# A change to a kernel

A Trainium2 kernel in Tile. Each change is traced through the code before it is run; then its result is given, and at the end why.

## The inputs

From the reference program:

~~~python
kernel_name = 'mk_prb_d2_jaxref_r4_4eaf77'
~~~

The reference program's inputs, by name, type and shape:

~~~text
L0_attn_x: float32 [8, 512, 256]
L0_attn_W_qkv: float32 [256, 768]
L0_attn_b_qkv: float32 [768]
L0_ffn_centroids: float32 [8, 256]
L0_ffn_ln_g: float32 [8, 256]
L0_ffn_ln_b: float32 [8, 256]
L0_ffn_w1: float32 [8, 1024, 256]
L0_ffn_b1: float32 [8, 1024]
L0_ffn_w2: float32 [8, 256, 1024]
L0_ffn_b2: float32 [8, 256]
L1_attn_Wqkv_w: float32 [768, 256]
L1_attn_Wqkv_b: float32 [768]
L1_attn_conv_w: float32 [256, 256, 3]
L1_attn_conv_b: float32 [256]
L1_attn_out_w: float32 [256, 256]
L1_attn_out_b: float32 [256]
L1_ffn_U1: float32 [256, 64]
L1_ffn_V1: float32 [64, 1024]
L1_ffn_b1: float32 [1024]
L1_ffn_U2: float32 [1024, 64]
L1_ffn_V2: float32 [64, 256]
L1_ffn_b2: float32 [256]
~~~

## The kernel

This version passes the check below. Parts that the changes do not touch are left out, as marked.

~~~python
from contextlib import ExitStack
import concourse.bass as bass
import concourse.tile as tile
from concourse import mybir
from concourse.bass import IndirectOffsetOnAxis
from concourse.masks import make_identity, make_upper_triangular
from concourse._compat import with_exitstack
F32 = mybir.dt.float32
BF16 = mybir.dt.bfloat16
I32 = mybir.dt.int32
AF = mybir.ActivationFunctionType
ALU = mybir.AluOpType
AX = mybir.AxisListType
ET = mybir.EngineType
PSUM = bass.MemoryType.PSUM
DRAM = bass.MemoryType.DRAM
P = 128
NB = 8
S = 512
D = 256
NC = S // P
NT = NB * NC
HG = 4
HD = 16
PH = 32
NE = 8
FF = 1024
NFC = FF // P
EPS = 1e-5
NEG = -1e30
TB = 256
NBLK = NB * S // TB + NE - 1
RANK = 64
STEPS = 8
LEAD = STEPS + 2
N_LATE = 4
MOE_PER_STEP = 2.5
LAG = 5
O_W1 = 0
O_W2 = O_W1 + 2 * FF
O_G = O_W2 + NFC * D
O_B = O_G + 2
O_B1 = O_B + 2
O_B2 = O_B1 + NFC
ROW = O_B2 + D
class At:
    def __init__(self, t):
        self.t = t
class Work:
    def __init__(self):
        self.due = []
        self.n = 0
        self.stream = iter(())
        self.gate = 0
        self.room = 0.0
    def add(self, earliest, deadline, cost, fn):
        self.due.append((deadline, self.n, earliest, cost, fn))
        self.n += 1
        self.due.sort(key=lambda d: d[:2])
    def before(self, t):
        while self.due and self.due[0][0] <= t:
            _, _, _, cost, fn = self.due.pop(0)
            self.room -= cost
            fn()
    def fill(self, t, per_step):
        self.room = min(self.room + per_step, 2 * per_step)
        while self.room > 0:
            ready = [d for d in self.due if d[2] <= t]
            if ready and ready[0][0] <= t + 4:
                d = ready[0]
            else:
                cost = next(self.stream, None) if self.gate <= t else None
                if isinstance(cost, At):
                    self.gate = cost.t
                    continue
                if cost is not None:
                    self.room -= cost
                    continue
                if not ready:
                    return
                d = ready[0]
            self.due.remove(d)
            self.room -= d[3]
            d[4]()
    def drain(self):
        while self.due:
            self.due.pop(0)[4]()
        for _ in self.stream:
            pass
@with_exitstack
def block_kernel(ctx: ExitStack, tc: tile.TileContext, x, a0_wqk, a0_bqk, a0_wv, a0_bv, cent, experts,
                 a1_wqk, a1_bqk, a1_wv, a1_bv, conv_w, conv_b, out_w, out_b, u1, v1, f_b1, u2, v2, f_b2, out):
    nc = tc.nc
    ctx.enter_context(tc.manual_schedule(engines={ET.PE, ET.DVE, ET.Activation, ET.Pool}))
    xr = x.rearrange("b (c p) d -> b p c d", p=P)
    outr = out.rearrange("b (c p) d -> b p c d", p=P)
    const = ctx.enter_context(tc.tile_pool(name="const", bufs=1))
    big = ctx.enter_context(tc.tile_pool(name="big", bufs=NB))
    work = ctx.enter_context(tc.tile_pool(name="work", bufs=2))
    small = ctx.enter_context(tc.tile_pool(name="small", bufs=4))
    ps_sc = ctx.enter_context(tc.tile_pool(name="ps_sc", bufs=1, space=PSUM))
    ps_av = ctx.enter_context(tc.tile_pool(name="ps_av", bufs=1, space=PSUM))
    ps_mm = ctx.enter_context(tc.tile_pool(name="ps_mm", bufs=3, space=PSUM))
    dram = ctx.enter_context(tc.tile_pool(name="dram", bufs=1, space=DRAM))
    acc = []
    for b in range(NB):
        a = big.tile([P, NC, D], F32, tag="acc", name=f"acc{b}")
        nc.sync.dma_start(out=a, in_=xr[b])
        acc.append(a)
    ident = const.tile([P, P], F32, name="ident")
    make_identity(nc, ident)
    ident_bf = const.tile([P, P], BF16, name="ident_bf")
    nc.vector.tensor_copy(ident_bf, ident)
    mask_t = const.tile([P, P], BF16, name="mask_t")
    nc.gpsimd.memset(mask_t, 0.0)
    nc.gpsimd.affine_select(
        out=mask_t, in_=mask_t, pattern=[[1, P]], compare_op=ALU.is_ge, fill=NEG, base=0, channel_multiplier=-1
    )
    cmask = const.tile([P, S], F32, name="cmask")
    nc.gpsimd.memset(cmask, 0.0)
    nc.gpsimd.affine_select(
        out=cmask[:, S - P :], in_=cmask[:, S - P :], pattern=[[-1, P]], compare_op=ALU.is_ge, fill=NEG, base=0,
        channel_multiplier=1,
    )
    vbuf = []
    def value_buffer(pool):
        v = pool.tile([P, NC, 16, PH], F32, name=f"v{len(vbuf)}")
        nc.gpsimd.memset(v, 0.0)
        nc.gpsimd.memset(v[:, :, :, HD : HD + 1], 1.0)
        vbuf.append(v)
    for _ in range(2):
        value_buffer(const)
    mbuf = []
    for i in range(2):
        m = const.tile([P, NC, 4, PH], F32, name=f"m{i}")
        nc.gpsimd.memset(m, 0.0)
        mbuf.append(m)
    def mm_tile(name):
        return ps_mm.tile([P, 512], F32, tag="mm", name=name)
    class Norms:
        def __init__(self, pool, bs, nm, twice):
            self.bs, self.nm, self.twice = bs, nm, twice
            n = len(bs) * NC
            self.mv = pool.tile([P, n, 2], F32, name=f"mv{nm}", bufs=1)
            self.rs = pool.tile([P, 2 if twice else 1, n], F32, name=f"rs{nm}", bufs=1)
            self.nm_t = pool.tile([P, n], F32, name=f"nm{nm}", bufs=1)
        def stats(self, i):
            src = acc[self.bs[i]]
            st = small.tile([P, NC, 6], F32, tag="st", name=f"st{self.nm}_{i}")
            for c in range(NC):
                nc.vector.bn_stats(st[:, c, :], src[:, c, :])
                nc.vector.bn_aggr(self.mv[:, i * NC + c, :], st[:, c, :])
        def close(self):
            rs = self.rs
            nc.vector.tensor_scalar(rs[:, 0, :], self.mv[:, :, 1], EPS, None, ALU.add)
            if self.twice:
                nc.vector.tensor_scalar(rs[:, 1, :], self.mv[:, :, 1], 1.0 + EPS, EPS * EPS, ALU.mult, ALU.add)
            nc.scalar.activation(rs, rs, AF.Sqrt)
            nc.vector.reciprocal(rs, rs)
            nc.vector.scalar_tensor_tensor(self.nm_t, self.mv[:, :, 0], -1.0, rs[:, 0, :], ALU.mult, ALU.mult)
        def norm(self, i, dst):
            for c in range(NC):
                n = i * NC + c
                nc.scalar.activation(
                    dst[:, c, :], acc[self.bs[i]][:, c, :], AF.Identity, bias=self.nm_t[:, n : n + 1],
                    scale=self.rs[:, 0, n : n + 1],
                )
    def to_features(src, dst, off, k, nm):
        ps = mm_tile(f"tf{nm}_{k}")
        for c in range(NC):
            nc.tensor.transpose(ps[:, c * P : (c + 1) * P], src[:, c, k * P : (k + 1) * P], ident)
        if k == 0:
            nc.vector.tensor_copy(dst[:, k, off : off + S], ps)
        else:
            nc.scalar.copy(dst[:, k, off : off + S], ps)
    def project(w, col, bias, src, dst, nm, eng):
        ps = mm_tile(f"pj{nm}")
        for k in range(2):
            nc.tensor.matmul(
                ps, lhsT=w[:, k, col : col + P], rhs=src[:, k, :], start=(k == 0), stop=(k == 1)
            )
        if eng == "v":
            nc.vector.tensor_scalar(dst, ps, bias, None, ALU.add)
        else:
            nc.scalar.activation(dst, ps, AF.Identity, bias=bias)
    def values(w, bias, src, dst, h, nm):
        ps = mm_tile(f"vl{nm}_{h}")
        for j in range(2):
            c = 2 * h + j
            for k in range(2):
                nc.tensor.matmul(
                    ps[:, j * D : (j + 1) * D],
                    lhsT=src[:, k, c * P : (c + 1) * P],
                    rhs=w[:, k, :],
                    start=(k == 0),
                    stop=(k == 1),
                )
        for j in range(2):
            nc.vector.tensor_tensor(
                dst[:, 2 * h + j, :, 0:HD],
                ps[:, j * D : (j + 1) * D].rearrange("p (h d) -> p h d", d=HD),
                bias.rearrange("p (h d) -> p h d", d=HD),
                ALU.add,
            )
    n_job = [0]
    class Job:
        def __init__(self, nm, causal, scale, v, g, done):
            self.nm, self.causal, self.scale, self.v, self.g, self.done = nm, causal, scale, v, g, done
            self.q = self.k = None
            self.m = mbuf[n_job[0] % 2]
            n_job[0] += 1
            self.e = {}
            self.av = None
            self.qcs = (0, 3, 2, 1) if causal else (0, 1, 2, 3)
        def scores(self, i):
            qc, pr = self.qcs[i // 2], i % 2
            nk = (qc + 1) * P if self.causal else S
            ps = ps_sc.tile([P, 2, S], F32, tag="mx", name=f"mx{self.nm}_{qc}_{pr}")
            mm = [
                lambda h=h: nc.tensor.matmul(
                    ps[:, h % 2, :nk],
                    lhsT=self.q[h * PH : (h + 1) * PH, qc * P : (qc + 1) * P],
                    rhs=self.k[h * PH : (h + 1) * PH, :nk],
                    start=True,
                    stop=True,
                )
                for h in (2 * pr, 2 * pr + 1)
            ]
            def after():
                if not self.causal:
                    nc.vector.tensor_reduce(
                        self.m[:, qc, 2 * pr : 2 * pr + 2, HD : HD + 1], ps[:, :, :nk], AX.X, ALU.max, negate=True
                    )
                    return
                for h in (2 * pr, 2 * pr + 1):
                    junk = l1.tile([P, S], BF16, tag="junk", name=f"jk{self.nm}_{qc}_{h}")
                    nc.vector.tensor_tensor_reduce(
                        out=junk[:, :nk], in0=ps[:, h % 2, :nk], in1=cmask[:, S - nk :], scale=1.0, scalar=-3e38,
                        op0=ALU.add, op1=ALU.max, accum_out=self.m[:, qc, h, HD : HD + 1],
                    )
            return mm, after
        def shift(self):
            ps = mm_tile(f"mt{self.nm}")
            for qc in range(NC):
                nc.tensor.transpose(
                    ps[:, qc * P : (qc + 1) * P], self.m[:, qc, :, :].rearrange("p h r -> p (h r)"), ident
                )
            nc.vector.tensor_tensor(self.q, self.q, ps, ALU.subtract if self.causal else ALU.add)
        def exps(self, i):
            kc, pr = i // 2, 1 - i % 2
            lo = kc * P if self.causal else 0
            ps = ps_sc.tile([P, 2, S], F32, tag="sc", name=f"sc{self.nm}_{kc}_{pr}")
            mm = [
                lambda h=h: nc.tensor.matmul(
                    ps[:, h % 2, lo:],
                    lhsT=self.k[h * PH : (h + 1) * PH, kc * P : (kc + 1) * P],
                    rhs=self.q[h * PH : (h + 1) * PH, lo:],
                    start=True,
                    stop=not self.causal,
                )
                for h in (2 * pr, 2 * pr + 1)
            ]
            def after():
                if self.causal:
                    for h in range(2):
                        nc.tensor.matmul(
                            ps[:, h, lo : lo + P], lhsT=ident_bf, rhs=mask_t, start=False, stop=True
                        )
                e = work.tile([P, 2, S], F32, tag="e", name=f"e{self.nm}_{kc}_{pr}", bufs=4)
                nc.scalar.activation(e[:, :, lo:], ps[:, :, lo:], AF.Exp, scale=self.scale)
                self.e[kc, pr] = e
            return mm, after
        def attend(self, kc):
            if kc == 0:
                self.av = ps_av.tile([P, S], F32, tag="av", name=f"av{self.nm}")
# ... lines 276 to 285 left out
    def run(jobs, work_of, per_step):
        total = STEPS * len(jobs) + LEAD + 2
        for t in range(total):
            work_of.t = t
            work_of.before(t)
            j, i = divmod(t, STEPS)
            mm, after = [], []
            if j < len(jobs):
                m, a = jobs[j].scores(i)
                mm += m
                after.append(a)
            j2, i2 = divmod(t - LEAD, STEPS)
            if 0 <= j2 < len(jobs):
                m, a = jobs[j2].exps(i2)
                mm += m
                after.append(a)
            for f in mm:
                f()
            for f in after:
                f()
            if i == 0 and 0 < j <= len(jobs):
                jobs[j - 1].shift()
            work_of.fill(t, per_step(t))
            j3, i3 = divmod(t - LEAD - 2, STEPS)
            if 0 <= j3 < len(jobs) and i3 % 2 == 0:
                jobs[j3].attend(i3 // 2)
                if i3 // 2 == NC - 1:
                    jobs[j3].done(jobs[j3], t)
        work_of.drain()
    def second_norm(bs, nm, pause):
        norms = Norms(mid, bs, nm, False)
        fgs = {}
        def gather(b):
            fgs[b] = mid.tile([P, NC, D], F32, tag="fg", name=f"fg{b}", bufs=2)
            for c in range(NC):
                t = b * NC + c
                nc.gpsimd.indirect_dma_start(
                    out=fgs[b][:, c, :],
                    out_offset=None,
                    in_=fs_d[:, :],
                    in_offset=IndirectOffsetOnAxis(ap=pos_i[:, t : t + 1], axis=0),
                )
# ... lines 328 to 339 left out
        for i in range(len(bs) + 1):
            if i < len(bs):
                b = bs[i]
                yns[b] = work.tile([P, NC, D], F32, tag="o", name=f"yn{b}")
                norms.norm(i, yns[b])
                nc.gpsimd.tensor_tensor(acc[b], acc[b], ob_sb.unsqueeze(1).to_broadcast([P, NC, D]), ALU.add)
            if i > 0:
                b = bs[i - 1]
                t = big.tile([P, 2, S], F32, tag="xT", name=f"yT{b}")
# ... lines 349 to 352 left out
    xT = []
    pos_i = const.tile([P, NT], I32, name="pos_i")
    alpha = const.tile([P, NT], F32, name="alpha")
    wrow_i = const.tile([P, NBLK], I32, name="wrow_i")
    hs_d = dram.tile([NBLK * TB, D], F32, name="hs_d")
    fs_d = dram.tile([NBLK * TB, D], F32, name="fs_d")
    xT1 = []
    mids = ExitStack()
    mid = mids.enter_context(tc.tile_pool(name="mid", bufs=1, side="right"))
    u1_sb = mid.tile([P, 2, 2, RANK], F32, name="u1_sb")
    v1_sb = mid.tile([P, FF], F32, name="v1_sb")
    v2_sb = mid.tile([P, D], F32, name="v2_sb")
    fb1_sb = mid.tile([P, NFC], F32, name="fb1_sb")
    u2_sb = mid.tile([P, NFC, RANK], F32, name="u2_sb")
    ob_sb = mid.tile([P, D], F32, name="ob_sb")
    def load_ffn():
        for i in range(2):
            r = slice(i * RANK, (i + 1) * RANK)
            nc.sync.dma_start(out=u1_sb[:, :, i, :], in_=u1)
            nc.sync.dma_start(out=v1_sb[r, :], in_=v1)
            nc.sync.dma_start(out=v2_sb[r, :], in_=v2)
        nc.sync.dma_start(out=fb1_sb, in_=f_b1)
        nc.sync.dma_start(out=u2_sb, in_=u2)
    with ExitStack() as l0:
        w0 = l0.enter_context(tc.tile_pool(name="w0", bufs=1))
        q0 = l0.enter_context(tc.tile_pool(name="q0", bufs=3))
        wqk0 = w0.tile([P, 2, 2 * HG * P], F32, name="wqk0")
        nc.scalar.dma_start(out=wqk0, in_=a0_wqk)
        bqk0 = w0.tile([P, 2 * HG], F32, name="bqk0")
        nc.scalar.dma_start(out=bqk0, in_=a0_bqk)
        wv0 = w0.tile([P, 2, D], F32, name="wv0")
        nc.scalar.dma_start(out=wv0, in_=a0_wv)
        bv0 = w0.tile([P, D], F32, name="bv0")
        nc.scalar.dma_start(out=bv0, in_=a0_bv)
        cent_sb = w0.tile([P, 2, NE], F32, name="cent_sb")
        nc.scalar.dma_start(out=cent_sb, in_=cent)
        later = ExitStack()
        pre = later.enter_context(tc.tile_pool(name="pre", bufs=1))
        aff = pre.tile([P, NT, NE], F32, name="aff")
        zeros = pre.tile([P, 2 * D], F32, name="zeros")
        nc.gpsimd.memset(zeros, 0.0)
        hs_z = hs_d.rearrange("(n p r) d -> n p (r d)", p=P, r=2)
        h0 = []
        def first_norm(norms, i):
            b = norms.bs[i]
            xn = work.tile([P, NC, D], F32, tag="o", name=f"xn{b}")
            norms.norm(i, xn)
            h = pre.tile([P, NC, D], F32, tag="h0", name=f"h0_{b}", bufs=NB)
# ... lines 401 to 409 left out
        def first_features(b, xn):
            t = big.tile([P, 2, S], F32, tag="xT", name=f"xT{b}")
            for k in range(2):
                to_features(xn, t, 0, k, f"a{b}")
            xT.append(t)
# ... lines 415 to 428 left out
        def pt(shape, name, tag=None, bufs=1):
            return pre.tile(shape, F32, name=name, tag=tag or name, bufs=bufs)
# ... lines 431 to 530 left out
        class Block:
            def __init__(self, moe, n):
                self.moe, self.n = moe, n
                self.w = moe.tile([P, ROW], F32, tag="w", name=f"w{n}")
                nc.gpsimd.indirect_dma_start(
                    out=self.w[:, :],
                    out_offset=None,
                    in_=experts,
                    in_offset=IndirectOffsetOnAxis(ap=wrow_i[:, n : n + 1], axis=0),
                )
                self.hs = moe.tile([P, TB // P, D], F32, tag="hs", name=f"hs{n}", bufs=1)
                nc.sync.dma_start(
                    out=self.hs, in_=hs_d[n * TB : (n + 1) * TB, :].rearrange("(j p) d -> p j d", p=P)
                )
            def features(self):
# ... lines 546 to 552 left out
                self.hsT = self.moe.tile([P, 2, TB], F32, tag="hsT", name=f"hsT{n}", bufs=1)
# ... lines 554 to 562 left out
            def hidden(self, f2):
                n, w = self.n, self.w
                if f2 == 0:
                    self.hT = self.moe.tile([P, NFC, TB], F32, tag="hT", name=f"hT{n}", bufs=1)
# ... lines 567 to 586 left out
            def output(self, q):
# ... lines 588 to 601 left out
                f = self.moe.tile([P, TB // P, D], F32, tag="f", name=f"f{n}", bufs=1)
# ... lines 603 to 611 left out
        def stream():
# ... lines 613 to 632 left out
            moe = later.enter_context(tc.tile_pool(name="moe", bufs=2, reuse_waits="tile"))
            load_ffn()
            nc.sync.dma_start(out=ob_sb, in_=out_b)
            fb2_sb = work.tile([P, D], F32, tag="og", name="fb2_sb")
# ... lines 637 to 656 left out
        todo = Work()
        def l0_done(job, t):
            tr = work.tile([P, 16, PH], F32, tag="av_sb", name=f"avt{job.nm}")
            nc.vector.transpose(tr, job.av.rearrange("p (a s) -> p s a", s=16))
            rec = small.tile([P, 16, 1], F32, tag="rec", name=f"rec{job.nm}")
            nc.vector.reciprocal(rec, tr[:, :, HD : HD + 1])
            o = work.tile([P, D], F32, tag="og", name=f"og{job.nm}")
            nc.vector.tensor_tensor(
                o.rearrange("p (s d) -> p s d", d=HD), tr[:, :, 0:HD], rec.to_broadcast([P, 16, HD]), ALU.mult
            )
            a = acc[job.b][:, job.g, :]
            nc.gpsimd.tensor_tensor(a, a, o, ALU.add)
        jobs = []
        for b in range(NB):
            for g in range(HG):
                job = Job(f"0_{b}_{g}", False, 1.0, vbuf[b % 2], g, l0_done)
                job.b = b
                jobs.append(job)
        def l0_project(job, which):
            nm = job.nm
            if which == 0:
                job.q = q0.tile([P, S], F32, tag="qT", name=f"q{nm}")
                project(wqk0, job.g * P, bqk0[:, job.g : job.g + 1], xT[job.b], job.q, f"q{nm}", "v")
            else:
                c = HG + job.g
                job.k = q0.tile([P, S], F32, tag="kT", name=f"k{nm}")
                project(wqk0, c * P, bqk0[:, c : c + 1], xT[job.b], job.k, f"k{nm}", "s")
        for i, job in enumerate(jobs):
            t0 = STEPS * i
            for which in range(2):
                todo.add(t0 - 6, t0 - 2 + which, 1.75, lambda job=job, which=which: l0_project(job, which))
            if job.g == 0:
                for h in range(2):
                    todo.add(
                        t0, t0 + LEAD + h, 1.75,
                        lambda job=job, h=h: values(wv0, bv0, xT[job.b], job.v, h, f"0_{job.b}"),
                    )
        norms = Norms(pre, (0,), "a", True)
        norms.stats(0)
        norms.close()
        first_features(0, first_norm(norms, 0))
        todo.stream = stream()
        run(jobs, todo, lambda t: MOE_PER_STEP)
        later.close()
    w1p = ctx.enter_context(tc.tile_pool(name="w1p", bufs=1, reuse_waits="tile"))
    def load(shape, src, name):
        t = w1p.tile(shape, F32, name=name)
        nc.sync.dma_start(out=t, in_=src)
        return t
    bqk1 = load([P, 2 * HG], a1_bqk, "bqk1")
    wqk1 = load([P, 2, 2 * HG * P], a1_wqk, "wqk1")
    wv1 = load([P, 2, D], a1_wv, "wv1")
    bv1 = load([P, D], a1_bv, "bv1")
    cw_sb = load([P, 2, 3, HG * P], conv_w, "cw_sb")
    cb_sb = load([P, HG], conv_b, "cb_sb")
    ow_sb = load([P, 2, D], out_w, "ow_sb")
    with tc.tile_pool(name="ffn", bufs=1, side="right", reuse_waits="tile") as ffn:
        def ffn_in(b):
            ps = mm_tile(f"fp{b}")
            for k in range(2):
                nc.tensor.matmul(
                    ps, lhsT=u1_sb[:, k, :, :].rearrange("p i r -> p (i r)"), rhs=xT1[b][:, k, :],
                    start=(k == 0), stop=(k == 1),
                )
            pT = ffn.tile([P, S], F32, tag="pT", name=f"pT{b}", bufs=2)
            nc.vector.tensor_copy(pT, ps)
            return pT
        def ffn_hidden(b, c2, pT):
            ps = ps_sc.tile([P, 2, S], F32, tag=("mx", "sc")[c2 % 2], name=f"fh{b}_{c2}")
# ... lines 726 to 730 left out
            hT = ffn.tile([P, 2, S], F32, tag="hT", name=f"gT{b}_{c2}", bufs=3)
# ... lines 732 to 737 left out
        def ffn_rank(pq, c2, hT):
            for i in range(2):
                nc.tensor.matmul(
                    pq[i * RANK : (i + 1) * RANK, :], lhsT=u2_sb[:, 2 * c2 + i, :], rhs=hT[:, i, :],
                    start=(c2 == 0), stop=(c2 == NFC // 2 - 1),
                )
        def ffn_out(b, pq):
            qT = ffn.tile([P, S], F32, tag="qT", name=f"fqT{b}", bufs=2)
            nc.vector.tensor_copy(qT, pq)
            for h in range(2):
                ps = mm_tile(f"fy{b}_{h}")
                for j in range(2):
                    c = 2 * h + j
                    nc.tensor.matmul(
                        ps[:, j * D : (j + 1) * D], lhsT=qT[:, c * P : (c + 1) * P], rhs=v2_sb, start=True, stop=True
                    )
                a = acc[b][:, 2 * h : 2 * h + 2, :].rearrange("p c d -> p (c d)")
                nc.vector.tensor_tensor(a, a, ps, ALU.add)
# ... lines 756 to 760 left out
        pq = None
        out_of = None
        for n, (b, c2) in enumerate(pairs):
            next(late, None)
            if c2 == 1 and b + 1 < NB:
                pTs[b + 1] = ffn_in(b + 1)
            if n + 1 < len(pairs):
                nb, nc2 = pairs[n + 1]
                ahead.append((nb, nc2, ffn_hidden(nb, nc2, pTs[nb])))
            _, _, hT = ahead.pop(0)
            if c2 == 0:
                pq = ps_av.tile([P, S], F32, tag="av", name=f"fq{b}")
            ffn_rank(pq, c2, hT)
            if c2 == NFC // 2 - 1:
                ffn_out(b, pq)
    mids.close()
    l1 = ctx.enter_context(tc.tile_pool(name="l1", bufs=2, reuse_waits="tile"))
    q1 = ctx.enter_context(tc.tile_pool(name="q1", bufs=3, reuse_waits="tile"))
    ctxT = []
    for i in range(2):
        t = l1.tile([P, 2, S + 2], F32, tag=f"ctxT{i}", name=f"ctxT{i}", bufs=1)
        nc.gpsimd.memset(t[:, :, 0:1], 0.0)
        nc.gpsimd.memset(t[:, :, S + 1 : S + 2], 0.0)
        ctxT.append(t)
    value_buffer(l1)
    o1 = {}
    todo1 = Work()
    def l1_project(job, which):
        b, g, nm = job.b, job.g, job.nm
        if which == 0:
            job.q = q1.tile([P, S], F32, tag="qT", name=f"q{nm}")
            project(wqk1, g * P, bqk1[:, g : g + 1], xT1[b], job.q, f"q{nm}", "v")
        else:
            job.k = q1.tile([P, S], F32, tag="kT", name=f"k{nm}", bufs=LAG + 4)
            project(wqk1, (HG + g) * P, bqk1[:, HG + g : HG + g + 1], xT1[b], job.k, f"k{nm}", "s")
    def convolve(job, k):
        b, g, nm = job.b, job.g, job.nm
        if k == 0:
            job.ps = mm_tile(f"cv{nm}")
        for tap in range(3):
            nc.tensor.matmul(
                job.ps,
                lhsT=cw_sb[:, k, tap, g * P : (g + 1) * P],
                rhs=ctxT[b % 2][:, k, tap : tap + S],
                start=(k == 0 and tap == 0),
                stop=(k == 1 and tap == 2),
            )
        if k == 1:
            job.q = q1.tile([P, S], F32, tag="qT", name=f"q{nm}")
            nc.vector.tensor_scalar(job.q, job.ps, cb_sb[:, g : g + 1], None, ALU.add)
            job.k = job.first.k
    def to_tokens(job, av_sb):
        ps = mm_tile(f"ot{job.nm}")
        for qc in range(NC):
            nc.tensor.transpose(ps[:, qc * P : (qc + 1) * P], av_sb[:, qc * P : (qc + 1) * P], ident)
        pv = ps.rearrange("p (c h r) -> p c h r", h=4, r=PH)
        rec = small.tile([P, NC, 4, 1], F32, tag="rec", name=f"rec{job.nm}")
        nc.vector.reciprocal(rec, pv[:, :, :, HD : HD + 1])
        nc.vector.tensor_tensor(
            job.o[:, :, 64 * job.g : 64 * job.g + 64].rearrange("p c (h d) -> p c h d", d=HD),
            pv[:, :, :, 0:HD],
            rec.to_broadcast([P, NC, 4, HD]),
            ALU.mult,
        )
    def l1_done(job, t):
        if job.g == 0:
            o1[job.key, job.b] = work.tile([P, NC, D], F32, tag="o", name=f"o{job.nm}")
        job.o = o1[job.key, job.b]
        av_sb = work.tile([P, S], F32, tag="av_sb", name=f"avs{job.nm}")
# ... lines 830 to 838 left out
        cT = l1.tile([P, 2, S], F32, tag="cT", name=f"cT{b}", bufs=1)
        res = l1.tile([P, NC, D], F32, tag="res", name=f"res{b}", bufs=1)
        for k in range(2):
            todo1.add(t + 2, t + 3, 0.5, lambda k=k: to_features(o, cT, 0, k, f"e{b}"))
        def project_out(h):
            ps = mm_tile(f"op{b}_{h}")
            for j in range(2):
                c = 2 * h + j
                for k in range(2):
                    nc.tensor.matmul(
                        ps[:, j * D : (j + 1) * D],
                        lhsT=cT[:, k, c * P : (c + 1) * P],
                        rhs=ow_sb[:, k, :],
                        start=(k == 0),
                        stop=(k == 1),
                    )
            nc.vector.tensor_tensor(
                res[:, 2 * h : 2 * h + 2, :].rearrange("p c d -> p (c d)"),
                acc[b][:, 2 * h : 2 * h + 2, :].rearrange("p c d -> p (c d)"),
                ps,
                ALU.add,
            )
            if h == 1:
                nc.sync.dma_start(out=outr[b], in_=res)
        for h in range(2):
            todo1.add(t + 4, t + 8 + h, 1.75, lambda h=h: project_out(h))
    firsts, jobs = [], []
    def l1_job(key, n):
        b, g = divmod(n, HG)
        job = Job(f"{key}_{b}_{g}", True, 0.25, vbuf[b % 3], g, l1_done)
        job.b, job.key = b, key
        t0 = STEPS * len(jobs)
        jobs.append(job)
        if key == 1:
            firsts.append(job)
            for which in range(2):
                todo1.add(t0 - 6, t0 - 2 + which, 1.75, lambda which=which: l1_project(job, which))
            if g == 0:
                for h in range(2):
                    todo1.add(
                        t0, t0 + LEAD + h, 1.75, lambda h=h: values(wv1, bv1, xT1[b], job.v, h, f"1_{b}")
                    )
        else:
            job.first = firsts[n]
            ready = STEPS * jobs.index(firsts[b * HG + HG - 1]) + LEAD + STEPS + 3
            for k in range(2):
                todo1.add(max(t0 - 6, ready), t0 - 3 + k, 2.6, lambda k=k: convolve(job, k))
    for n in range(NB * HG + LAG):
        if n < NB * HG:
            l1_job(1, n)
        if n >= LAG:
            l1_job(2, n - LAG)
    run(jobs, todo1, lambda t: 0.9)
def _heads(a, np):
    out = np.zeros((*a.shape[:-1], 16, PH), a.dtype)
    out[..., :HD] = a.reshape(*a.shape[:-1], 16, HD)
    return out.reshape(*a.shape[:-1], 16 * PH)
def _rows(a):
    return a.reshape(2, P, -1).transpose(1, 0, 2)
def _layout(i, np):
    def qkv(w, b):
        kb = _heads(b[D : 2 * D], np).reshape(16, PH)
        kb[:, HD] = 1
        wqk = np.concatenate([_heads(w[:, :D], np), _heads(w[:, D : 2 * D], np)], axis=1)
        bqk = np.concatenate([_heads(b[:D], np).reshape(HG, P), kb.reshape(HG, P)], axis=0)
        return _rows(wqk), bqk.T, _rows(w[:, 2 * D :]), wide(b[2 * D :])
    def wide(a):
        return np.broadcast_to(a[None, :], (P, a.shape[0]))
    g = {k: np.asarray(v) for k, v in i.items()}
    a0 = qkv(g["L0_attn_W_qkv"], g["L0_attn_b_qkv"])
    a1 = qkv(g["L1_attn_Wqkv_w"].T, g["L1_attn_Wqkv_b"])
    def per_part(a):
        return a.reshape(NE, -1, P).transpose(0, 2, 1)
    experts = np.concatenate(
        [
            g["L0_ffn_w1"].reshape(NE, FF, 2, P).transpose(0, 3, 2, 1).reshape(NE, P, 2 * FF),
            g["L0_ffn_w2"].reshape(NE, D, NFC, P).transpose(0, 3, 2, 1).reshape(NE, P, NFC * D),
            per_part(g["L0_ffn_ln_g"]),
            per_part(g["L0_ffn_ln_b"]),
            per_part(g["L0_ffn_b1"]),
            np.broadcast_to(g["L0_ffn_b2"][:, None, :], (NE, P, D)),
        ],
        axis=2,
    ).reshape(NE * P, ROW)
    conv = _heads(g["L1_attn_conv_w"].transpose(1, 2, 0), np)
    conv = conv.reshape(2, P, 3, HG * P).transpose(1, 0, 2, 3)
    return {
        "x": g["L0_attn_x"],
        "a0_wqk": a0[0], "a0_bqk": a0[1], "a0_wv": a0[2], "a0_bv": a0[3],
        "cent": _rows(g["L0_ffn_centroids"].T),
        "experts": experts,
        "a1_wqk": a1[0], "a1_bqk": a1[1], "a1_wv": a1[2], "a1_bv": a1[3],
        "conv_w": conv,
        "conv_b": _heads(g["L1_attn_conv_b"], np).reshape(HG, P).T,
        "out_w": _rows(g["L1_attn_out_w"].T),
        "out_b": wide(g["L1_attn_out_b"]),
        "u1": _rows(g["L1_ffn_U1"]),
        "v1": g["L1_ffn_V1"],
        "f_b1": g["L1_ffn_b1"].reshape(NFC, P).T,
        "u2": g["L1_ffn_U2"].reshape(NFC, P, RANK).transpose(1, 0, 2),
        "v2": g["L1_ffn_V2"],
        "f_b2": wide(g["L1_ffn_b2"]),
    }
def kernel(**inputs):
    import numpy as np
    import concourse.bacc as bacc
    from concourse.bass_utils import run_bass_kernel_spmd as run
    nc = bacc.Bacc("TRN2", target_bir_lowering=False, num_devices=1)
    arrays, args = {}, []
    for name, a in _layout(inputs, np).items():
        a = np.ascontiguousarray(a)
        arrays[f"in_{name}"] = a
        args.append(nc.dram_tensor(f"in_{name}", a.shape, mybir.dt.from_np(a.dtype), kind="ExternalInput").ap())
    args.append(nc.dram_tensor("out_0", (NB, S, D), F32, kind="ExternalOutput").ap())
# ... lines 953 to 957 left out
~~~

## The check

Each version is built for the chip and then run in the instruction-level simulator with its race detector on. The run must end, and the outputs must be finite and agree with the reference within bounds. A version can fail by a data race, a semaphore race, a deadlock, NaN or inf, wrong values, a read of memory that it has not written, or a refusal by the build. The simulator fills memory that was never written with NaN and refuses most reads of bytes that still belong to an earlier tile. Tile gives a tile its slot at its first write; tiles of one tag take their slots in the order in which the code first writes them, while other ready work may be reordered; a deadlock over slots is found when the kernel is built.

## Change 1, to the kernel above

~~~diff
--- before.py
+++ after.py
@@ -32,7 +32,7 @@
 NBLK = NB * S // TB + NE - 1
 RANK = 64
 STEPS = 8
-LEAD = STEPS + 2
+LEAD = STEPS + 4
 N_LATE = 4
 MOE_PER_STEP = 2.5
 LAG = 5
@@ -91,7 +91,7 @@
 def block_kernel(ctx: ExitStack, tc: tile.TileContext, x, a0_wqk, a0_bqk, a0_wv, a0_bv, cent, experts,
                  a1_wqk, a1_bqk, a1_wv, a1_bv, conv_w, conv_b, out_w, out_b, u1, v1, f_b1, u2, v2, f_b2, out):
     nc = tc.nc
-    ctx.enter_context(tc.manual_schedule(engines={ET.PE, ET.DVE, ET.Activation, ET.Pool}))
+    ctx.enter_context(tc.manual_schedule(engines={ET.PE, ET.DVE, ET.Activation, ET.Pool, ET.SP}))
     xr = x.rearrange("b (c p) d -> b p c d", p=P)
     outr = out.rearrange("b (c p) d -> b p c d", p=P)
     const = ctx.enter_context(tc.tile_pool(name="const", bufs=1))
@@ -116,25 +116,14 @@
     nc.gpsimd.affine_select(
         out=mask_t, in_=mask_t, pattern=[[1, P]], compare_op=ALU.is_ge, fill=NEG, base=0, channel_multiplier=-1
     )
-    cmask = const.tile([P, S], F32, name="cmask")
-    nc.gpsimd.memset(cmask, 0.0)
-    nc.gpsimd.affine_select(
-        out=cmask[:, S - P :], in_=cmask[:, S - P :], pattern=[[-1, P]], compare_op=ALU.is_ge, fill=NEG, base=0,
-        channel_multiplier=1,
-    )
     vbuf = []
     def value_buffer(pool):
-        v = pool.tile([P, NC, 16, PH], F32, name=f"v{len(vbuf)}")
+        v = pool.tile([P, NC, 16, PH], F32, name=f"v{len(vbuf)}", bufs=1)
         nc.gpsimd.memset(v, 0.0)
         nc.gpsimd.memset(v[:, :, :, HD : HD + 1], 1.0)
         vbuf.append(v)
     for _ in range(2):
         value_buffer(const)
-    mbuf = []
-    for i in range(2):
-        m = const.tile([P, NC, 4, PH], F32, name=f"m{i}")
-        nc.gpsimd.memset(m, 0.0)
-        mbuf.append(m)
     def mm_tile(name):
         return ps_mm.tile([P, 512], F32, tag="mm", name=name)
     class Norms:
@@ -173,16 +162,30 @@
             nc.vector.tensor_copy(dst[:, k, off : off + S], ps)
         else:
             nc.scalar.copy(dst[:, k, off : off + S], ps)
-    def project(w, col, bias, src, dst, nm, eng):
+    def key_buffers(pool, n, sign, nm):
+        ks = []
+        for i in range(n):
+            k = pool.tile([P, S], F32, name=f"{nm}{i}", bufs=1)
+            nc.vector.memset(k, sign)
+            ks.append(k)
+        return ks
+    def spread(src, dst, half):
+        nc.sync.dma_start(
+            out=dst.rearrange("(h r) s -> h r s", r=PH)[:, 0:HD, :],
+            in_=src[half * 64 : (half + 1) * 64, :].rearrange("(h d) s -> h d s", d=HD),
+        )
+    def project(w, col, bias, src, pool, nm, eng):
         ps = mm_tile(f"pj{nm}")
         for k in range(2):
             nc.tensor.matmul(
                 ps, lhsT=w[:, k, col : col + P], rhs=src[:, k, :], start=(k == 0), stop=(k == 1)
             )
+        st = pool.tile([P, S], F32, tag=f"st{eng}", name=f"st{nm}", bufs=1)
         if eng == "v":
-            nc.vector.tensor_scalar(dst, ps, bias, None, ALU.add)
+            nc.vector.tensor_scalar(st, ps, bias, None, ALU.add)
         else:
-            nc.scalar.activation(dst, ps, AF.Identity, bias=bias)
+            nc.scalar.activation(st, ps, AF.Identity, bias=bias)
+        return st
     def values(w, bias, src, dst, h, nm):
         ps = mm_tile(f"vl{nm}_{h}")
         for j in range(2):
@@ -202,25 +205,25 @@
                 bias.rearrange("p (h d) -> p h d", d=HD),
                 ALU.add,
             )
-    n_job = [0]
     class Job:
         def __init__(self, nm, causal, scale, v, g, done):
             self.nm, self.causal, self.scale, self.v, self.g, self.done = nm, causal, scale, v, g, done
             self.q = self.k = None
-            self.m = mbuf[n_job[0] % 2]
-            n_job[0] += 1
+            self.m = None
             self.e = {}
             self.av = None
-            self.qcs = (0, 3, 2, 1) if causal else (0, 1, 2, 3)
+            self.qcs = (1, 0, 3, 2) if causal else (0, 1, 2, 3)
         def scores(self, i):
             qc, pr = self.qcs[i // 2], i % 2
             nk = (qc + 1) * P if self.causal else S
+            if i == 0:
+                self.m = small.tile([P, 4, NC], F32, tag="m", name=f"m{self.nm}")
             ps = ps_sc.tile([P, 2, S], F32, tag="mx", name=f"mx{self.nm}_{qc}_{pr}")
             mm = [
                 lambda h=h: nc.tensor.matmul(
                     ps[:, h % 2, :nk],
-                    lhsT=self.q[h * PH : (h + 1) * PH, qc * P : (qc + 1) * P],
-                    rhs=self.k[h * PH : (h + 1) * PH, :nk],
+                    lhsT=self.q[h * PH : h * PH + HD, qc * P : (qc + 1) * P],
+                    rhs=self.k[h * PH : h * PH + HD, :nk],
                     start=True,
                     stop=True,
                 )
@@ -229,23 +232,25 @@
             def after():
                 if not self.causal:
                     nc.vector.tensor_reduce(
-                        self.m[:, qc, 2 * pr : 2 * pr + 2, HD : HD + 1], ps[:, :, :nk], AX.X, ALU.max, negate=True
+                        self.m[:, 2 * pr : 2 * pr + 2, qc : qc + 1], ps[:, :, :nk], AX.X, ALU.max, negate=True
                     )
                     return
                 for h in (2 * pr, 2 * pr + 1):
                     junk = l1.tile([P, S], BF16, tag="junk", name=f"jk{self.nm}_{qc}_{h}")
                     nc.vector.tensor_tensor_reduce(
                         out=junk[:, :nk], in0=ps[:, h % 2, :nk], in1=cmask[:, S - nk :], scale=1.0, scalar=-3e38,
-                        op0=ALU.add, op1=ALU.max, accum_out=self.m[:, qc, h, HD : HD + 1],
+                        op0=ALU.add, op1=ALU.max, accum_out=self.m[:, h, qc : qc + 1],
                     )
             return mm, after
         def shift(self):
             ps = mm_tile(f"mt{self.nm}")
-            for qc in range(NC):
-                nc.tensor.transpose(
-                    ps[:, qc * P : (qc + 1) * P], self.m[:, qc, :, :].rearrange("p h r -> p (h r)"), ident
-                )
-            nc.vector.tensor_tensor(self.q, self.q, ps, ALU.subtract if self.causal else ALU.add)
+            nc.tensor.transpose(ps[0 : 4 * NC, 0:P], self.m.rearrange("p h c -> p (h c)"), ident)
+            mT = small.tile([4 * NC, P], F32, tag="mT", name=f"mT{self.nm}")
+            nc.vector.tensor_copy(mT, ps[0 : 4 * NC, 0:P])
+            nc.sync.dma_start(
+                out=self.q[HD:P:PH, :].rearrange("h (c s) -> h c s", c=NC),
+                in_=mT.rearrange("(h c) s -> h c s", c=NC),
+            )
         def exps(self, i):
             kc, pr = i // 2, 1 - i % 2
             lo = kc * P if self.causal else 0
@@ -253,8 +258,8 @@
             mm = [
                 lambda h=h: nc.tensor.matmul(
                     ps[:, h % 2, lo:],
-                    lhsT=self.k[h * PH : (h + 1) * PH, kc * P : (kc + 1) * P],
-                    rhs=self.q[h * PH : (h + 1) * PH, lo:],
+                    lhsT=self.k[h * PH : h * PH + HD + 1, kc * P : (kc + 1) * P],
+                    rhs=self.q[h * PH : h * PH + HD + 1, lo:],
                     start=True,
                     stop=not self.causal,
                 )
@@ -303,7 +308,7 @@
                 f()
             for f in after:
                 f()
-            if i == 0 and 0 < j <= len(jobs):
+            if i == 1 and 0 < j <= len(jobs):
                 jobs[j - 1].shift()
             work_of.fill(t, per_step(t))
             j3, i3 = divmod(t - LEAD - 2, STEPS)
@@ -375,10 +380,11 @@
         nc.sync.dma_start(out=u2_sb, in_=u2)
     with ExitStack() as l0:
         w0 = l0.enter_context(tc.tile_pool(name="w0", bufs=1))
-        q0 = l0.enter_context(tc.tile_pool(name="q0", bufs=3))
-        wqk0 = w0.tile([P, 2, 2 * HG * P], F32, name="wqk0")
+        q0 = l0.enter_context(tc.tile_pool(name="q0", bufs=4))
+        wqk0 = w0.tile([P, 2, 2 * D], F32, name="wqk0")
         nc.scalar.dma_start(out=wqk0, in_=a0_wqk)
-        bqk0 = w0.tile([P, 2 * HG], F32, name="bqk0")
+        bqk0 = w0.tile([P, 4], F32, name="bqk0")
+        kbuf0 = key_buffers(w0, 4, 1.0, "k0_")
         nc.scalar.dma_start(out=bqk0, in_=a0_bqk)
         wv0 = w0.tile([P, 2, D], F32, name="wv0")
         nc.scalar.dma_start(out=wv0, in_=a0_wv)
@@ -672,19 +678,23 @@
                 job = Job(f"0_{b}_{g}", False, 1.0, vbuf[b % 2], g, l0_done)
                 job.b = b
                 jobs.append(job)
-        def l0_project(job, which):
-            nm = job.nm
-            if which == 0:
-                job.q = q0.tile([P, S], F32, tag="qT", name=f"q{nm}")
-                project(wqk0, job.g * P, bqk0[:, job.g : job.g + 1], xT[job.b], job.q, f"q{nm}", "v")
-            else:
-                c = HG + job.g
-                job.k = q0.tile([P, S], F32, tag="kT", name=f"k{nm}")
-                project(wqk0, c * P, bqk0[:, c : c + 1], xT[job.b], job.k, f"k{nm}", "s")
+        def l0_project(i, which):
+            b, g = divmod(i, HG)
+            c = 2 * which + g // 2
+            nm = f"{'qk'[which]}0_{i}"
+            st = project(wqk0, c * P, bqk0[:, c : c + 1], xT[b], q0, nm, "vs"[which])
+            for n in range(2):
+                job = jobs[i + n]
+                if which == 0:
+                    job.q = q0.tile([P, S], F32, tag="qT", name=f"q{job.nm}")
+                else:
+                    job.k = kbuf0[(i + n) % 4]
+                spread(st, (job.q, job.k)[which], n)
         for i, job in enumerate(jobs):
             t0 = STEPS * i
-            for which in range(2):
-                todo.add(t0 - 6, t0 - 2 + which, 1.75, lambda job=job, which=which: l0_project(job, which))
+            if i % 2 == 0:
+                for which in range(2):
+                    todo.add(t0 - 7, t0 - 4 + which, 1.75, lambda i=i, which=which: l0_project(i, which))
             if job.g == 0:
                 for h in range(2):
                     todo.add(
@@ -703,12 +713,12 @@
         t = w1p.tile(shape, F32, name=name)
         nc.sync.dma_start(out=t, in_=src)
         return t
-    bqk1 = load([P, 2 * HG], a1_bqk, "bqk1")
-    wqk1 = load([P, 2, 2 * HG * P], a1_wqk, "wqk1")
+    bqk1 = load([P, 4], a1_bqk, "bqk1")
+    wqk1 = load([P, 2, 2 * D], a1_wqk, "wqk1")
     wv1 = load([P, 2, D], a1_wv, "wv1")
     bv1 = load([P, D], a1_bv, "bv1")
-    cw_sb = load([P, 2, 3, HG * P], conv_w, "cw_sb")
-    cb_sb = load([P, HG], conv_b, "cb_sb")
+    cw_sb = load([P, 2, 3, D], conv_w, "cw_sb")
+    cb_sb = load([P, 2], conv_b, "cb_sb")
     ow_sb = load([P, 2, D], out_w, "ow_sb")
     with tc.tile_pool(name="ffn", bufs=1, side="right", reuse_waits="tile") as ffn:
         def ffn_in(b):
@@ -775,40 +785,58 @@
                 ffn_out(b, pq)
     mids.close()
     l1 = ctx.enter_context(tc.tile_pool(name="l1", bufs=2, reuse_waits="tile"))
-    q1 = ctx.enter_context(tc.tile_pool(name="q1", bufs=3, reuse_waits="tile"))
+    q1 = ctx.enter_context(tc.tile_pool(name="q1", bufs=7, reuse_waits="tile"))
     ctxT = []
     for i in range(2):
         t = l1.tile([P, 2, S + 2], F32, tag=f"ctxT{i}", name=f"ctxT{i}", bufs=1)
         nc.gpsimd.memset(t[:, :, 0:1], 0.0)
         nc.gpsimd.memset(t[:, :, S + 1 : S + 2], 0.0)
         ctxT.append(t)
+    cmask = l1.tile([P, S], F32, name="cmask", bufs=1)
+    nc.gpsimd.memset(cmask, 0.0)
+    nc.gpsimd.affine_select(
+        out=cmask[:, S - P :], in_=cmask[:, S - P :], pattern=[[-1, P]], compare_op=ALU.is_ge, fill=NEG, base=0,
+        channel_multiplier=1,
+    )
     value_buffer(l1)
     o1 = {}
     todo1 = Work()
-    def l1_project(job, which):
-        b, g, nm = job.b, job.g, job.nm
-        if which == 0:
-            job.q = q1.tile([P, S], F32, tag="qT", name=f"q{nm}")
-            project(wqk1, g * P, bqk1[:, g : g + 1], xT1[b], job.q, f"q{nm}", "v")
-        else:
-            job.k = q1.tile([P, S], F32, tag="kT", name=f"k{nm}", bufs=LAG + 4)
-            project(wqk1, (HG + g) * P, bqk1[:, HG + g : HG + g + 1], xT1[b], job.k, f"k{nm}", "s")
-    def convolve(job, k):
-        b, g, nm = job.b, job.g, job.nm
+    kbuf1 = key_buffers(l1, LAG + 6, -1.0, "k1_")
+    def l1_project(n, which):
+        b, g = divmod(n, HG)
+        c = 2 * which + g // 2
+        nm = f"{'qk'[which]}1_{n}"
+        st = project(wqk1, c * P, bqk1[:, c : c + 1], xT1[b], q1, nm, "vs"[which])
+        for i in range(2):
+            job = firsts[n + i]
+            if which == 0:
+                job.q = q1.tile([P, S], F32, tag="qT", name=f"q{job.nm}")
+            else:
+                job.k = kbuf1[(n + i) % len(kbuf1)]
+            spread(st, (job.q, job.k)[which], i)
+    cv = {}
+    def convolve(n, k):
+        b, g = divmod(n, HG)
+        c = g // 2
         if k == 0:
-            job.ps = mm_tile(f"cv{nm}")
+            cv[n] = mm_tile(f"cv{n}")
         for tap in range(3):
             nc.tensor.matmul(
-                job.ps,
-                lhsT=cw_sb[:, k, tap, g * P : (g + 1) * P],
+                cv[n],
+                lhsT=cw_sb[:, k, tap, c * P : (c + 1) * P],
                 rhs=ctxT[b % 2][:, k, tap : tap + S],
                 start=(k == 0 and tap == 0),
                 stop=(k == 1 and tap == 2),
             )
-        if k == 1:
-            job.q = q1.tile([P, S], F32, tag="qT", name=f"q{nm}")
-            nc.vector.tensor_scalar(job.q, job.ps, cb_sb[:, g : g + 1], None, ALU.add)
-            job.k = job.first.k
+        if k == 0:
+            return
+        st = q1.tile([P, S], F32, tag="stv", name=f"stc{n}", bufs=1)
+        nc.vector.tensor_scalar(st, cv.pop(n), cb_sb[:, c : c + 1], None, ALU.add)
+        for i in range(2):
+            job = seconds[n + i]
+            job.q = q1.tile([P, S], F32, tag="qT", name=f"q{job.nm}")
+            job.k = firsts[n + i].k
+            spread(st, job.q, i)
     def to_tokens(job, av_sb):
         ps = mm_tile(f"ot{job.nm}")
         for qc in range(NC):
@@ -862,7 +890,7 @@
                 nc.sync.dma_start(out=outr[b], in_=res)
         for h in range(2):
             todo1.add(t + 4, t + 8 + h, 1.75, lambda h=h: project_out(h))
-    firsts, jobs = [], []
+    firsts, seconds, jobs = [], [], []
     def l1_job(key, n):
         b, g = divmod(n, HG)
         job = Job(f"{key}_{b}_{g}", True, 0.25, vbuf[b % 3], g, l1_done)
@@ -871,37 +899,31 @@
         jobs.append(job)
         if key == 1:
             firsts.append(job)
-            for which in range(2):
-                todo1.add(t0 - 6, t0 - 2 + which, 1.75, lambda which=which: l1_project(job, which))
+            if n % 2 == 0:
+                for which in range(2):
+                    todo1.add(t0 - 7, t0 - 4 + which, 1.75, lambda which=which: l1_project(n, which))
             if g == 0:
                 for h in range(2):
                     todo1.add(
                         t0, t0 + LEAD + h, 1.75, lambda h=h: values(wv1, bv1, xT1[b], job.v, h, f"1_{b}")
                     )
         else:
-            job.first = firsts[n]
+            seconds.append(job)
             ready = STEPS * jobs.index(firsts[b * HG + HG - 1]) + LEAD + STEPS + 3
-            for k in range(2):
-                todo1.add(max(t0 - 6, ready), t0 - 3 + k, 2.6, lambda k=k: convolve(job, k))
+            if n % 2 == 0:
+                for k in range(2):
+                    todo1.add(max(t0 - 8, ready), t0 - 5 + k, 2.6, lambda k=k: convolve(n, k))
     for n in range(NB * HG + LAG):
         if n < NB * HG:
             l1_job(1, n)
         if n >= LAG:
             l1_job(2, n - LAG)
     run(jobs, todo1, lambda t: 0.9)
-def _heads(a, np):
-    out = np.zeros((*a.shape[:-1], 16, PH), a.dtype)
-    out[..., :HD] = a.reshape(*a.shape[:-1], 16, HD)
-    return out.reshape(*a.shape[:-1], 16 * PH)
 def _rows(a):
     return a.reshape(2, P, -1).transpose(1, 0, 2)
 def _layout(i, np):
     def qkv(w, b):
-        kb = _heads(b[D : 2 * D], np).reshape(16, PH)
-        kb[:, HD] = 1
-        wqk = np.concatenate([_heads(w[:, :D], np), _heads(w[:, D : 2 * D], np)], axis=1)
-        bqk = np.concatenate([_heads(b[:D], np).reshape(HG, P), kb.reshape(HG, P)], axis=0)
-        return _rows(wqk), bqk.T, _rows(w[:, 2 * D :]), wide(b[2 * D :])
+        return _rows(w[:, : 2 * D]), b[: 2 * D].reshape(4, P).T, _rows(w[:, 2 * D :]), wide(b[2 * D :])
     def wide(a):
         return np.broadcast_to(a[None, :], (P, a.shape[0]))
     g = {k: np.asarray(v) for k, v in i.items()}
@@ -920,8 +942,7 @@
         ],
         axis=2,
     ).reshape(NE * P, ROW)
-    conv = _heads(g["L1_attn_conv_w"].transpose(1, 2, 0), np)
-    conv = conv.reshape(2, P, 3, HG * P).transpose(1, 0, 2, 3)
+    conv = g["L1_attn_conv_w"].transpose(1, 2, 0).reshape(2, P, 3, D).transpose(1, 0, 2, 3)
     return {
         "x": g["L0_attn_x"],
         "a0_wqk": a0[0], "a0_bqk": a0[1], "a0_wv": a0[2], "a0_bv": a0[3],
@@ -929,7 +950,7 @@
         "experts": experts,
         "a1_wqk": a1[0], "a1_bqk": a1[1], "a1_wv": a1[2], "a1_bv": a1[3],
         "conv_w": conv,
-        "conv_b": _heads(g["L1_attn_conv_b"], np).reshape(HG, P).T,
+        "conv_b": g["L1_attn_conv_b"].reshape(2, P).T,
         "out_w": _rows(g["L1_attn_out_w"].T),
         "out_b": wide(g["L1_attn_out_b"]),
         "u1": _rows(g["L1_ffn_U1"]),
~~~

### Trace

1. The diff, in order.
 - `LEAD` goes from 10 to 12, and `ET.SP` joins `manual_schedule`.
 - `cmask` moves into pool `l1`. `mbuf` is removed. `value_buffer` gets `bufs=1`.
 - `key_buffers` makes persistent key tiles. `spread` adds two-row-group DMAs on SP.
 - `project` writes a staging tile (tag `stv` or `sts`, one slot).
 - `Job.m` becomes a `[P, 4, NC]` tile from `small`. The causal `qcs` order changes. Scores read 16 rows per head and exps read 17.
 - `shift` uses one transpose, a copy to `mT` and a DMA into rows 16, 48, 80 and 112 of `q`. It moves to `i == 1`.
 - Layer 0: `q0` has 4 slots, `kbuf0` has 4 fixed tiles, projection is by pairs, with window `t0 - 7` to `t0 - 4 + which`.
 - Layer 1: `q1` has 7 slots, `kbuf1` has 11 tiles, and projection and convolution are by pairs.
 - The host layout drops the zero padding of weights and biases.

2. Host shapes. `w[:, : 2 * D]` is [256, 512], and `_rows` gives [128, 2, 512], matching `wqk0 = w0.tile([P, 2, 2 * D]...)`. The bias `.reshape(4, P).T` is [128, 4]. In `c = 2 * which + g // 2`, even pair bases give g = 0 or 2, so c is 0, 1 for q and 2, 3 for k. The convolution weight is [128, 2, 3, 256], read at `c * P` with c = 0 or 1. All of these agree.

3. Who writes the rows the matmuls read? Scores read rows h*32 to h*32+15, which `spread` writes. Exps read row h*32+16 too. For `k` that row is the memset of 1.0 or -1.0, and for `q` it is the DMA in `shift`. With layer 0 negating the maximum and k = 1, the product subtracts the maximum; in layer 1 the maximum is positive and k = -1. The signs close. The rows above 16 of `q` are never written and never read. `m` is fully written before its transpose: 4 heads by 4 values of qc. [P,16] transposes to [16,P], inside one bank.

4. Is `shift` in time? Job j is shifted at t = 8(j+1)+1 = 8j+9, after its scores end at 8j+7. Its exps start at 8j+12. Order is right.

5. The causal order (1, 0, 3, 2) only permutes the writes to `m`. `cmask` is made in `l1` before `run(jobs, todo1, ...)`, and layer 0 never takes the causal branch, so its later creation closes.

6. `spread` views SBUF as `"(h r) s -> h r s"`, with a second dimension that steps partitions. The Trainium skill's DMA page warns that a DMA pattern whose non-leading dimension steps whole partitions builds and runs but mis-addresses on silicon, because the partition comes from dim 0 only. Whether the simulator does that is not settled by the code. It remains a possible wrong-value fault.

7. Lifetimes of layer 0's `q` slots. Exps of job j run at t = 8j+LEAD to 8j+LEAD+7, now 8j+12 to 8j+19. The tag `qT` in `q0` has 4 slots. Jobs 0 to 3 fill them. The pair 4, 5 has t0 = 32, so `todo.add(t0 - 7, t0 - 4 + which, ...)` gives earliest 25 and deadlines 28 (q) and 29 (k). Job 0's exps end at t = 19, so job 4 takes its slot. Job 1's exps end at t = 8+19 = 27. So job 5's `q`, first written by its `spread`, has no slot until the exps of step 27 have run. With the old LEAD of 10 that end would have been step 25, before that step's `fill`.

8. When are the two projections issued? `fill(25)` finds q with deadline 28 <= 25+4, so it takes precedence over the stream. With any positive room it runs, costing 1.75 and leaving room above -1.75. At t = 26 room gains 2.5 and is above 0.75. The k item has deadline 29 <= 30, so it runs in `fill(26)` at the latest; with enough room it already runs at 25. The stream's costs are in omitted lines; only a debt of 2.5 or more left by step 24 would bar q at 25. With the stream gated or exhausted, room rises instead. The same arithmetic holds for every pair from i = 4 to 30: earliest 8i-7, and the end of job i-3's exps at 8i-5.

9. Does q's early request alone stall? SP, now in code order, holds job 5's `spread` until the exps of step 27 release job 1's `q`. PE would reach them if they needed nothing behind that DMA. Job 2's `shift` is issued at t = 25 before `fill`, so its DMA is ahead. This part alone closes.

10. What does the k projection add? `job.k = kbuf0[(i + n) % 4]` gives job 5 `kbuf0[1]`, the very tile job 1 reads. It is a persistent tile, so dependencies follow code order. The `spread` into `kbuf0[1]` is written in the code at step 25 or 26; `exps(7)` of job 1 follows at step 27, reading `self.k[h * PH : h * PH + HD + 1, kc * P ...]` with kc = 3. That read therefore depends on the new k spread.

11. Closing the loop:
 - SP order: q spread of job 4, q spread of job 5, k spread of job 4, k spread of job 5.
 - The q spread of job 5 waits for job 1's slot, which needs job 1's last exps at step 27.
 - Those exps wait for the k spread of job 5, which writes `kbuf0[1]`.
 - That spread stands behind the q spread of job 5 on SP, whose order is fixed by `ET.SP` in `manual_schedule`.

 This is a cycle. Could another slot serve job 5? Jobs 2 and 3 end their exps at steps 35 and 43, and job 4 is new, so all four are held. If the cycle were somehow passed, job 1 would use job 5's keys for kc = 3, giving wrong values.

12. Layer 1 keys. From the steady part, first n is job 2n-5 and second n is job 2n+6. Second n's exps end at 8(2n+6)+19 = 16n+67. Buffer n is rewritten by first n+11, job 2n+17, at about 16n+121 at the earliest. The 11 buffers suffice there. Layer 1's remaining timing cannot come first, since layer 0 is scheduled earlier.

13. Weighing. The first fault met is the layer 0 cycle at pair 4, 5, between the four `qT` slots, the reused `kbuf0[1]` and SP's fixed order. It follows unless hidden stream costs delay q in each affected pair. The partition view of step 6, and the stale-key read, rank behind it as wrong values. The forecast is a deadlock found when the kernel is built.

Verdict before the run: it deadlocks (chance of passing: 9 in 100).

### Result

The version deadlocked.

~~~text
DeadlockException: Deadlock detected!
Tile q0_1_1_744 (needed by I-745, InstDMACopy from kernel.py::173) is waiting for a slot of tag 'qT' of pool 'q0' (bufs=4); all of that tag's slots are held by q0_0_1_221, q0_0_2_358, q0_0_3_360, q0_1_0_742.
If the tiles on a line above must be live at the same time, raise bufs= for their tag or give some of them another tag.
  line 974, in kernel: with tile.TileContext(nc) as tc:
~~~

## Trying a fix

Step 11 found it: `q0_1_1_744` is job 5's `q`, and the four named holders are jobs 2, 3, 1 and 4. Requests must follow job i-3's exps, at `t0 - 5`. Likewise, layer 1's first convolution has deadline 43, before its `ready` of 47.

~~~diff
--- before.py
+++ after.py
@@ -695,5 +695,5 @@
             if i % 2 == 0:
                 for which in range(2):
-                    todo.add(t0 - 7, t0 - 4 + which, 1.75, lambda i=i, which=which: l0_project(i, which))
+                    todo.add(t0 - 5, t0 - 4 + which, 1.75, lambda i=i, which=which: l0_project(i, which))
             if job.g == 0:
                 for h in range(2):
@@ -913,5 +913,5 @@
             if n % 2 == 0:
                 for k in range(2):
-                    todo1.add(max(t0 - 8, ready), t0 - 5 + k, 2.6, lambda k=k: convolve(n, k))
+                    todo1.add(max(t0 - 8, ready), min(max(t0 - 5, ready + 1) + k, t0), 2.6, lambda k=k: convolve(n, k))
     for n in range(NB * HG + LAG):
         if n < NB * HG:
~~~

`fill(t0 - 5)` follows the last exps of job i-3, so slot and key buffer are free in code order. The first convolution gets deadlines 48 and 48, still ahead of its scores at step 48. No space is added. In layer 1 at most 6 of 7 `qT` slots are live. Left risks are the partition views of `spread` and `shift`, and left-out SP loads in the stream under the fixed order. Chance of passing: 70 in 100.

The patched version stopped with an error in the simulator.

~~~text
ValueError: stq0_0_217: access pattern [[8192, 4], [1, 8192]] at element offset 0, with 4-byte elements, spans bytes [0, 32768) of each partition, counted from the tensor's first byte there, but the tensor's bytes there are [0, 2048). On trn2 a run past the end does not wrap into the next partition: it lands on whatever is allocated after the tensor in the same one. Keep the access inside the tensor, or allocate one tensor that covers the whole range
~~~

### A second try, on top of the first

The build now completes, so the slot cycle is gone and a fault that it hid shows. `stq0_0_217` is a `[P, S]` staging tile, 2048 bytes per partition. `spread` views 64 of its rows as `"(h d) s -> h d s"`, so a head is 16 × 512 = 8192 elements in `[[8192, 4], [1, 8192]]`. The second dimension steps partitions, and the run spans 32768 bytes of one partition, the rule of step 6. The destination view has the same slip, and so has `mT` in `shift`, viewed as `"(h c) s -> h c s"`. A repair must keep partitions in dimension 0 alone. `spread` needs one DMA per head. `shift` needs each head's 512 maxima in one row, which four transposes supply; joining 16 short rows by DMA would take 16 copies.

~~~diff
--- before.py
+++ after.py
@@ -171,8 +171,7 @@
         return ks
     def spread(src, dst, half):
-        nc.sync.dma_start(
-            out=dst.rearrange("(h r) s -> h r s", r=PH)[:, 0:HD, :],
-            in_=src[half * 64 : (half + 1) * 64, :].rearrange("(h d) s -> h d s", d=HD),
-        )
+        for h in range(4):
+            r = half * 64 + h * HD
+            nc.sync.dma_start(out=dst[h * PH : h * PH + HD, :], in_=src[r : r + HD, :])
     def project(w, col, bias, src, pool, nm, eng):
         ps = mm_tile(f"pj{nm}")
@@ -245,11 +244,11 @@
         def shift(self):
             ps = mm_tile(f"mt{self.nm}")
-            nc.tensor.transpose(ps[0 : 4 * NC, 0:P], self.m.rearrange("p h c -> p (h c)"), ident)
-            mT = small.tile([4 * NC, P], F32, tag="mT", name=f"mT{self.nm}")
-            nc.vector.tensor_copy(mT, ps[0 : 4 * NC, 0:P])
-            nc.sync.dma_start(
-                out=self.q[HD:P:PH, :].rearrange("h (c s) -> h c s", c=NC),
-                in_=mT.rearrange("(h c) s -> h c s", c=NC),
-            )
+            for qc in range(NC):
+                nc.tensor.transpose(ps[0:4, qc * P : (qc + 1) * P], self.m[:, :, qc], ident)
+            mT = small.tile([4, S], F32, tag="mT", name=f"mT{self.nm}", bufs=1)
+            nc.vector.tensor_copy(mT, ps[0:4, :])
+            for h in range(4):
+                r = h * PH + HD
+                nc.sync.dma_start(out=self.q[r : r + 1, :], in_=mT[h : h + 1, :])
         def exps(self, i):
             kc, pr = i // 2, 1 - i % 2
~~~

Each copy now has its partitions in dimension 0 and stays inside its tile's row. The four transposes fill `ps[0:4, :]`, one bank, and row h holds head h's maxima in query order. `mT` takes one slot of 2048 bytes, as much as four slots of 512 did, and its release lies in earlier code. The new risk is the larger number of DMAs; faults in layer 1 or in left-out lines may also have been hidden. Chance of passing: 77 in 100.

The patched version passed the check.

The build and the simulator run both complete, so the patch cures the cycle and the partition views; the patched version was not run on a chip. No run tested the convolution deadline alone, and the lines that fill `ctxT` are left out. No run moved the q and k requests of layer 0 apart either, so the share of `kbuf0[1]` in the cycle rests on the trace. Given up are two steps of early projection in layer 0, the single transpose, and the single DMA per `spread` and per `shift`. "would take 16 copies" is false: four would do, each stepping `mT` and `q` rows in dimension 0.

## Why change 1 failed

A tile takes its slot at its first write, as stated under the check; that the slot is freed only after the old tile's last access is inferred. Before the change, job i's request at `t0 - 6` followed job i-3's last exps at 8i-7, and keys rotated as tagged tiles.

The second rule, from the Trainium skill's DMA page and the simulator's error: SBUF partitions come from dimension 0 alone. Before the change `project` wrote `q` and `k` directly, with no DMA.

On a chip. The build stops while the instructions are being ordered, so no program exists and nothing reaches a chip.

The trace in hindsight. The forecast was right. Steps 7 to 11 decided it and hold.

False: step 1, "two-row-group DMAs"; one `spread` fills four 16-row groups.

False: step 12, "about 16n+121 at the earliest". First n+11 has t0 = 16n+136, so its pair is ready at 16n+129 when n+11 is even, and at 16n+113 when odd. Both exceed 16n+67, so its conclusion stands.

Step 8 depended on costs in left-out `stream` lines; the result shows that the early placement happened.

Step 6 left the partition stepping open as possible wrong values; the first try's run settles it for the staging source, which the simulator refuses with an error. The step missed the same pattern in `shift`'s `"(h c) s -> h c s"`, and the trace missed the first convolution's deadline of 43 against its `ready` of 47. The first convolution of the last batch has the same fault: second 28 is job 60, with deadline 475 against a `ready` of 479. The patched version changes the views in `spread` and `shift` and both deadlines.

To carry over. When a change projects two jobs at once into rotating slots and lengthens the time each is read, compare the second job's write step with the last read of the job whose slot and fixed buffer it takes. Do this in code order for every queue that is manually ordered. Then check that each SBUF side of a DMA steps partitions in dimension 0 alone; the Trainium skill's DMA page exempts only a destination walked through a shape register.
